# A change to a kernel

A Trainium2 kernel in raw Bass. Each change is traced through the code before it is run; then its result is given, and at the end why.

## The inputs

From the reference program:

~~~python
kernel_name = 'mk_lm_tower_d1_tok_ids256_r4_ffdf00'
~~~

The reference program's inputs, by name, type and shape:

~~~text
x: int32 [2, 2048]
mask_BS_i0_1: int32 [2, 2048]
itok_BS_0_299: int32 [2, 2048]
L0_tok_skill_w: float32 [21]
L0_tok_skill_b: float32 [21]
L0_tok_att_w: float32 [21]
L0_tok_att_b: float32 [21]
L0_tok_mast_w: float32 [22]
L0_tok_mast_b: float32 [22]
L0_tok_proj_w: float32 [64, 64]
L0_tok_proj_b: float32 [64]
L0_attn_W_in: float32 [256, 64]
L0_attn_conv_w: float32 [128, 128]
L0_attn_conv_b: float32 [128]
L0_attn_x_proj_w: float32 [2, 48, 128]
L0_attn_dt_w: float32 [2, 128, 16]
L0_attn_dt_b: float32 [2, 128]
L0_attn_A_logs: float32 [256, 16]
L0_attn_Ds: float32 [256]
L0_attn_ln_w: float32 [128]
L0_attn_ln_b: float32 [128]
L0_attn_W_out: float32 [64, 128]
L0_ffn_route_id: int32 [64]
L0_ffn_Wi: float32 [128, 64]
L0_ffn_bi: float32 [128]
L0_ffn_Wr: float32 [2, 16, 128, 128]
L0_ffn_br: float32 [2, 16, 128]
L0_ffn_Ws: float32 [2, 1, 128, 128]
L0_ffn_bs: float32 [2, 1, 128]
L0_ffn_Wo: float32 [64, 128]
L0_ffn_bo: float32 [64]
~~~

## The kernel

This version passes the check below. Parts that the changes do not touch are left out, as marked.

~~~python
from contextlib import ExitStack
import concourse.bass as bass
from concourse import mybir
F32 = mybir.dt.float32
BF16 = mybir.dt.bfloat16
I32 = mybir.dt.int32
U16 = mybir.dt.uint16
ALU = mybir.AluOpType
ACT = mybir.ActivationFunctionType
AX = mybir.AxisListType
ds = bass.ds
B, L = 2, 2048
NSK = 75
E = 64
DI = 128
K = 2
N = 16
R = 16
HID = 128
NX = 16
NL = 2
NR = 64
TG = B * L // NR
T = B * L
NC = T // 128
CB = L // 128
HC = 512
CQ = L // HC
NSEG = B * K * CQ
TB = HC // 128
PG = 32
NP = N // 2
NA = 2
CN = 4
CB_ = N // CN
NCR = 3
NPV = 3
NH = N // 2
NF = 4
FR = 3 * 3 * NF
BR = 96
EPS = 1e-5
XMAX = 39.0
Q = T // HC
# ... lines 45 to 57 stand in the diff
    k = r // CQ
    return b, k, b * CQ + (r if k == 0 else K * CQ - 1 - r)
def bursts(s):
    if s == 0:
        return {1: (0, 3), 3: (1, 0), 6: (1, 1), 9: (1, 2), 13: (1, 3)}
    return {n: (s + 1, i) for i, n in enumerate((0, 4, 8, 13))} if s + 1 < NSEG else {}
def copies(s):
    if s == 0:
        at = {(0, 2): (0, 0, 0, 0), (0, 3): (2, 2, 2, 2), (1, 0): (4, 4, 5, 5), (1, 1): (7, 7, 8, 8),
              (1, 2): (10, 10, 11, 11), (1, 3): (14, 14, 15, 15)}
    elif s + 1 < NSEG:
        at = {(s + 1, i): (4 * i + 2, 4 * i + 2, 4 * i + 3, 4 * i + 3) for i in range(4)}
# ... lines 70 to 76 stand in the diff
            return ctx.enter_context(nc.sbuf_tensor(name, shape, dt))
        def sem(name):
            return ctx.enter_context(nc.semaphore(name))
        ps = ctx.enter_context(nc.psum_tensor("ps", [128, 8, 512], F32))
        cf = sb("cf", [128, CFW])
        cbf = sb("cbf", [128, CBW], BF16)
# ... lines 83 to 94 left out
        wi_ = sb("wi_", [128, HID])
        si = sb("si", [HID, NL, HID])
        wo_ = sb("wo_", [HID, 128])
        brh = sb("brh", [BR, NL * HID], BF16)
        brp = sb("brp", [BR, NL * HID], BF16)
        rtb = sb("rtb", [BR, NR], I32)
        ohr = sb("ohr", [BR, NR], BF16)
        rt = sb("rt", [1, NR], I32)
        rtw = sb("rtw", [1, 4, NR])
        slot = sb("slot", [1, NR], I32)
        dsum = sb("dsum", [DI, 1])
        eps = sb("eps", [128, 1])
# ... lines 107 to 114 stand in the diff
        val = sb("val", [128, 3, NC])
        ss = sb("ss", [128, 3, NC])
        gram = sb("gram", [128, NF * NF])
        wpair = sb("wpair", [E, NF, NF])
        w2 = sb("w2", [E, FR])
        gx = sb("gx", [DI, FR])
        GC = 3 * 128
        g36 = sb("g36", [FR, GC], BF16)
# ... lines 123 to 129 stand in the diff
        dut = sb("dut", [128, 2, TB, DI])
        bd = sb("bd", [128, TB, N, PG])
# ... lines 132 to 134 left out
        NBIG = 2 * N * HC + NPV * 2 * HC + NCR * CN * HC
        big = sb("big", [128, NBIG])
# ... lines 137 to 151 stand in the diff
        dw = big[0:R, 16768:17024].rearrange("p (k d) -> p k d", k=K)
        br = big[0:BR, 17024:17280]
        brr = big[0:BR, 17280:17536]
        rest = big[:, 17536:17792].rearrange("p (v f) -> p v f", v=2)
        sq, rs, tt, hn, fa, fb = (hb[:, 0, 3 + 2 * w:5 + 2 * w, :] for w in range(6))
# ... lines 157 to 176 stand in the diff
        xz_ready, xz_done = sem("xz_ready"), sem("xz_done")
        x_ready, x_min, x_exp, x_ln, x_delta, x_du = (sem(n) for n in (
            "dt_ready", "dt_clamped", "dt_exp", "dt_ln", "delta", "du"))
        dut_ready, dut_copied, bt_ready, d_built = (sem(n) for n in (
            "du_t", "du_t_copied", "b_t", "b_diag"))
        c_ready, c_copied, carried = sem("c_rows"), sem("c_rows_copied"), sem("carried")
        c_stored = [sem(f"c_stored{q}") for q in range(Q)]
        c_loaded = [sem(f"c_spread{r}") for r in range(NCR)]
        b_ready, b_copied, b_copied_v, a_ready, scan_done = (sem(n) for n in (
            "b_ready", "b_copied", "b_copied_vector", "a_ready", "scan_done"))
        p_done, sum_done, y_taken = (sem(n) for n in (
            "p_done", "sum_done", "y_taken"))
        q_sq, q_var, q_ln, q_rs, q_t1, q_t, q_o = (sem(n) for n in (
            "y_squared", "y_var", "y_ln", "y_rstd", "y_scaled", "y_gated", "o_ready"))
        q_sq2, q_var2, q_ln2, q_rs2, q_hn, q_w, q_f0, q_l0, q_f1, q_l1, q_f2, q_wo, q_out = (
            sem(n) for n in ("h1_squared", "h1_var", "h1_ln", "h1_rstd", "h1_normed", "wi_ready", "f0_ready",
                             "l0_ready", "f1_ready", "l1_ready", "f2_ready", "wo_ready", "out_ready"))
        we_loaded = [[sem(f"experts_loaded{p}{half}") for half in range(2)] for p in range(2)]
        out_stored = sem("out_stored")
        W2, WDT = slice(0, FR), slice(FR, FR + K * DI)
        GX, GRAM = slice(WDT.stop, WDT.stop + FR), slice(WDT.stop + FR, WDT.stop + FR + NF * NF)
        def con(name, rows=128):
            a, b_ = CF[name]
            return cf[0:rows, a:b_]
# ... lines 201 to 203 left out
        def cb_view(ap):
            return ap.rearrange("p (b c) -> p c b", b=B)
# ... lines 206 to 215 left out
        def tokens(s):
            q = segment(s)[2]
            return slice(q * HC, (q + 1) * HC)
        def last(s):
            return HC - 1 if segment(s)[1] == 0 else 0
        def cbn(name, rows=128):
            a, b_ = CBF[name]
            return cbf[0:rows, a:b_]
# ... lines 224 to 235 stand in the diff
        dut_bank = [PB, YB] + [PB] * (NSEG - 2)
        bank_in, bank_var, bank_h1, bank_ffn = (0, 7), (1, 2), (3, 4), (5, 6)
# ... lines 238 to 240 left out
        def b_room(t, i, g):
            half = i // 2
            return hb[:, t % 2, half * NH:(half + 1) * NH, :].rearrange("p n (k t) -> p n k t", t=128)[
                :, :, 2 * (i % 2):2 * (i % 2) + 2, g * PG:(g + 1) * PG]
        block = ctx.enter_context(nc.Block())
# ... lines 246 to 267 stand in the diff
                    sp.wait_ge(c_copied, rows_copied(s))
                    sp.dma_start(crow[q], cst[:]).then_inc(c_stored[q], 16)
                    sp.wait_ge(c_stored[q], 16)
                for i in range(CB_):
                    blk = s * CB_ + i
                    opt_ge(sp, p_done, (blk - NCR + 1) * (CN // 2), blk >= NCR)
# ... lines 274 to 279 stand in the diff
                    experts(sp, 2 * qq + p + 2, p, 0)
                for p in range(2):
                    sp.wait_ge(q_out, 2 * qq + p + 1)
                    sp.dma_start(out[:, ds((2 * qq + p) * HC, HC)], z[0:E, ds((2 * qq + p) * HC, HC)]
                                 ).then_inc(out_stored, 16)
            for q in (Q - 2, Q - 1):
                sp.wait_ge(q_out, q + 1)
                sp.dma_start(out[:, q * HC:(q + 1) * HC], z[0:E, q * HC:(q + 1) * HC]).then_inc(out_stored, 16)
# ... lines 288 to 304 stand in the diff
                pool.tensor_tensor(du[:, s % 2, :], dl[:, s % 3, :], u[:, tokens(s)], ALU.mult).then_inc(x_du, 1)
            def pair(s, j):
                at = s * NP + j
                blk = s * CB_ + 2 * j // CN
                n = 2 * j % CN
                pool.wait_ge(c_loaded[blk % NCR], 16 * (blk // NCR + 1))
                opt_ge(pool, sum_done, 2 * (at - NPV + 1), at >= NPV)
                pool.wait_ge(scan_done, 2 * at + 2)
                pool.tensor_tensor(pv[:, at % NPV], hb[:, s % 2, 2 * j:2 * j + 2, :], cr[:, blk % NCR, n:n + 2, :],
                                   ALU.mult).then_inc(p_done, 1)
            gained(1)
            for s in range(NSEG):
                for j in range(NP):
# ... lines 318 to 323 stand in the diff
                    experts(pool, 2 * qq + p + 2, p, 1)
        @block.scalar
        def _(act):
# ... lines 327 to 337 stand in the diff
            act.wait_ge(set2, 1)
            act.activation(gx[:], ps[:, 7, GX], ACT.Copy).then_inc(set2_sb, 1)
            act.activation(gram[:], ps[:, 7, GRAM], ACT.Copy).then_inc(gram_sb, 1)
            act.wait_ge(s_late, 16 * 7)
            act.activation(na[:], al[:], ACT.Exp).then_inc(exp_a, 1)
            act.wait_ge(exp_a, 1)
            act.activation(na[:], na[:], ACT.Copy, scale=-1.0).then_inc(neg_a, 1)
            act.wait_ge(ss_ready, 4)
            act.activation(ss[:, 2, :], ss[:, 1, :], ACT.Ln).then_inc(rstd_ready, 1)
            act.wait_ge(rstd_ready, 1)
# ... lines 348 to 355 stand in the diff
                                   ).then_inc(xz_done, 1)
            act.preload_act_table_set("natural_log_exp_and_others")
# ... lines 358 to 362 left out
            def copy_c(s):
# ... lines 364 to 366 left out
                act.activation(cst[:], ps[0:K * N, c_bank[s], :], ACT.Copy).then_inc(c_copied, 1)
            def copy_dut(s):
                act.wait_ge(dut_ready, s + 1)
                opt_ge(act, b_ready, 4 * 4 * (s - 1), s > 1)
                act.activation(dut[:, s % 2].rearrange("p c d -> p (c d)"), ps[:, dut_bank[s], :], ACT.Copy
                               ).then_inc(dut_copied, 1)
            def copy_b(t, i, g):
# ... lines 374 to 377 left out
                act.activation(b_room(t, i, g), b_bank(g), ACT.Copy).then_inc(b_copied, 1)
            def carry_on(s, h):
                act.wait_ge(scan_done, s * N + NH * (h + 1))
                act.activation(carry[:, h * NH:(h + 1) * NH], hb[:, s % 2, h * NH:(h + 1) * NH, last(s + 1)], ACT.Copy
# ... lines 382 to 398 left out
            def early(n):
                for q in range(2):
                    step = n - 1 - q
                    if step == 0:
                        act.wait_ge(p_done, (NSEG - 1) * NP - 1)
                        act.wait_ge(carried, carries(NSEG - 1, 1))
# ... lines 405 to 429 left out
            act.wait_ge(neg_a, 1)
# ... lines 431 to 496 left out
            act.wait_ge(y_taken, taken(NSEG - 1))
# ... lines 498 to 513 left out
        @block.vector
        def _(dve):
# ... lines 516 to 586 stand in the diff
            dve.wait_ge(ss_ready, 1)
            dve.wait_ge(gram_sb, 1)
            dve.tensor_tensor(outg[:], outer[:], gram[:].unsqueeze(2).to_broadcast([128, NF * NF, NC]), ALU.mult
                              ).then_inc(ss_ready, 1)
            dve.wait_ge(ss_ready, 2)
            dve.tensor_reduce(ss[:, 0, :], outg[:].rearrange("p f c -> p c f"), AX.X, ALU.add).then_inc(ss_ready, 1)
            dve.wait_ge(ss_ready, 3)
            dve.tensor_scalar(ss[:, 1, :], ss[:, 0, :], 0.0, EPS, ALU.max, ALU.add).then_inc(ss_ready, 1)
            def in_parts(v, t0):
                fv = f2[:, v, :].rearrange("p (f c) -> p c f", f=NF)
                rv = rest[:, v, :].rearrange("p (f c) -> p c f", f=NF)
                def thrice(ap):
                    return ap.unsqueeze(2).to_broadcast([128, NC, 3, NF])
                dve.tensor_copy(parts[:, v, :, 0], thrice(fv)).then_inc(part_step, 1)
                dve.wait_ge(part_step, t0 + 1)
                dve.tensor_tensor(rv, fv, parts[:, v, :, 0, 0], ALU.subtract).then_inc(part_step, 1)
                dve.wait_ge(part_step, t0 + 2)
                dve.tensor_copy(parts[:, v, :, 1], thrice(rv)).then_inc(part_step, 1)
                dve.wait_ge(part_step, t0 + 3)
                dve.tensor_tensor(parts[:, v, :, 2], thrice(rv), parts[:, v, :, 1], ALU.subtract
                                  ).then_inc(part_step, 1)
            dve.wait_ge(rstd_ready, 2)
            dve.tensor_tensor(ftn, ft, ss[:, 0, :].unsqueeze(1).to_broadcast([128, NF, NC]), ALU.mult
                              ).then_inc(part_step, 1)
            dve.wait_ge(part_step, 1)
# ... lines 612 to 617 left out
            dve.wait_ge(s_late, 16 * 7)
            dve.tensor_tensor(dsum[:], chn("d0"), chn("d1"), ALU.add).then_inc(dsum_ready, 1)
            dve.wait_ge(dsum_ready, 1)
            dve.tensor_scalar(dcen[:], con("cen128"), dsum[:, 0:1], None, ALU.mult).then_inc(dcen_ready, 1)
            dve.tensor_reduce(pmean[:, 2:3], wou[:, 0:E], AX.X, ALU.add).then_inc(wou_step, 1)
            dve.wait_ge(wou_step, 1)
            dve.tensor_scalar(pmean[:, 3:4], pmean[:, 2:3], -1.0 / E, None, ALU.mult).then_inc(wou_step, 1)
            dve.wait_ge(wou_step, 2)
            dve.tensor_scalar(wou[:, E:2 * E], wou[:, 0:E], pmean[:, 3:4], None, ALU.add).then_inc(wou_step, 1)
            dve.tensor_copy(brh[:], br[:]).then_inc(bias_step, 1)
            dve.wait_ge(bias_step, 1)
            dve.scalar_tensor_tensor(brr[:], brh[:], con("mbr", BR)[:, 0:1], br[:], ALU.mult, ALU.add
                                     ).then_inc(bias_step, 1)
# ... lines 631 to 633 left out
            dve.scalar_tensor_tensor(brp[:], brh[:], con("mbr", BR)[:, 1:2], brr[:], ALU.mult, ALU.add
                                     ).then_inc(bias_step, 1)
            dve.tensor_scalar(ohr[:], rtb[:], con("eid", BR)[:, 0:1], con("eid", BR)[:, 1:2], ALU.is_equal, ALU.max
                              ).then_inc(bias_step, 1)
            dve.tensor_copy(rtw[:, 0, :], rt[:]).then_inc(route_step, 1)
            dve.wait_ge(route_step, 1)
            dve.tensor_scalar(rtw[:, 1, :], rtw[:, 0, :], 0.0, None, ALU.is_ge).then_inc(route_step, 1)
            dve.wait_ge(route_step, 2)
            dve.scalar_tensor_tensor(rtw[:, 2, :], rtw[:, 0, :], float(NX), rtw[:, 1, :], ALU.is_lt, ALU.mult
                                     ).then_inc(route_step, 1)
            dve.wait_ge(route_step, 3)
            dve.scalar_tensor_tensor(rtw[:, 3, :], rtw[:, 0, :], -float(NX), rtw[:, 2, :], ALU.add, ALU.mult
                                     ).then_inc(route_step, 1)
            dve.wait_ge(route_step, 4)
            dve.tensor_scalar(slot[:], rtw[:, 3, :], float(NX), None, ALU.add).then_inc(route_step, 1)
# ... lines 649 to 652 left out
            def clamped(s):
# ... lines 654 to 656 left out
                dve.tensor_scalar(xe[:], ps[:, dt_bank[s], :], chn(f"dt_b{k}"), XMAX,
                                  ALU.add, ALU.min).then_inc(x_min, 1)
            def delta(s):
                k = segment(s)[1]
                dve.wait_ge(x_ln, s + 1)
                dve.scalar_tensor_tensor(dl[:, s % 3, :], ps[:, dt_bank[s], :], chn(f"dt_b{k}"),
                                         xe[:], ALU.add, ALU.max).then_inc(x_delta, 1)
            def diagonal(s, i):
                dve.wait_ge(bt_ready, s + 1)
                opt_ge(dve, b_ready, 4 * (4 * (s - 1) + 3 + i // 2), s > 0)
                dve.tensor_tensor(bd[:, i], ps[:, SB_, i * N:(i + 1) * N].unsqueeze(2).to_broadcast([128, N, PG]),
                                  con("id32").unsqueeze(1).to_broadcast([128, N, PG]), ALU.mult).then_inc(d_built, 1)
# ... lines 669 to 671 left out
            def scan(s, n):
# ... lines 673 to 676 left out
                half = n // NH
                if n % NH == 0:
                    dve.wait_ge(b_copied, copied(s, 2 * half + 1, 4))
# ... lines 680 to 686 left out
            def early(n):
                for q in range(2):
                    step = n - 1 - q
                    if step == 4:
                        dve.wait_ge(q_rs, q + 1)
                        dve.scalar_tensor_tensor(tt[:, q, :], u[:, q * HC:(q + 1) * HC], chn("ln_w"), rs[:, q, :],
                                                 ALU.mult, ALU.mult).then_inc(q_t1, 1)
                    elif step == 5:
                        dve.wait_ge(q_t1, q + 1)
                        dve.scalar_tensor_tensor(tt[:, q, :], tt[:, q, :], chn("ln_b"), z[:, q * HC:(q + 1) * HC],
                                                 ALU.add, ALU.mult).then_inc(q_t, 1)
# ... lines 698 to 706 left out
            dve.tensor_tensor(du[:, 0, :], dl[:, 0, :], u[:, tokens(0)], ALU.mult).then_inc(x_du, 1)
# ... lines 708 to 732 left out
            def gated(qq):
                for p in range(2):
                    q = 2 * qq + p
                    dve.wait_ge(q_rs, q + 1)
                    dve.scalar_tensor_tensor(tt[:, p, :], u[:, ds(q * HC, HC)], chn("ln_w"), rs[:, p, :],
                                             ALU.mult, ALU.mult).then_inc(q_t1, 1)
                for p in range(2):
                    q = 2 * qq + p
                    dve.wait_ge(q_t1, q + 1)
                    dve.scalar_tensor_tensor(tt[:, p, :], tt[:, p, :], chn("ln_b"), z[:, ds(q * HC, HC)],
                                             ALU.add, ALU.mult).then_inc(q_t, 1)
            def normed(qq):
                for p in range(2):
                    dve.wait_ge(q_rs2, 2 * qq + p + 1)
                    dve.tensor_tensor(hn[E:128, p, :], ps[E:128, bank_h1[p], :], rs[E:128, p, :], ALU.mult
                                      ).then_inc(q_hn, 1)
            def result(qq):
                for p in range(2):
                    q = 2 * qq + p
                    h = z[0:E, ds(q * HC, HC)]
                    dve.wait_ge(q_wo, q + 1)
                    dve.scalar_tensor_tensor(h, ps[0:E, bank_ffn[p], :], chn("bo", E), h, ALU.add, ALU.add
# ... lines 755 to 757 left out
                normed(qq + 1)
                result(qq)
# ... lines 760 to 789 stand in the diff
            for k in range(K):
# ... lines 791 to 814 stand in the diff
                                     parts[:, v, 8 * c0 + i].rearrange("p i j f -> p (i j f)"), cbn("ident"))
# ... lines 816 to 822 stand in the diff
            for w in range(2):
                wt = g36[:, 128 + w * DI:128 + (w + 1) * DI]
                for i in range(Q):
# ... lines 826 to 830 left out
                    if w * Q + i in (3, 5, 7, 9):
                        c0 = (w * Q + i - 3) // 2
                        pe.wait_ge(part_step, 9)
# ... lines 834 to 874 left out
            def burst(t, i):
# ... lines 876 to 879 left out
                pe.wait_ge(dut_copied, t + 2 if i == 3 and 0 < t < NSEG - 1 else t + 1)
                pe.wait_ge(d_built, t * TB + 2 * (i % 2) + 2)
                ns = slice(i // 2 * NH, (i // 2 + 1) * NH)
                for k in range(2):
                    blk = 2 * (i % 2) + k
# ... lines 885 to 898 left out
            def add_up(s, j):
                at = s * NP + j
                pe.wait_ge(p_done, at + 1)
# ... lines 902 to 927 left out
            def early(n):
                for q in range(2):
                    step = n - 1 - q
                    if step == 1:
                        pe.wait_ge(q_sq, q + 1)
                        pe.matmul(ps[:, early_var[q], :], con("one128"), sq[:, q, :], start=True, stop=True
# ... lines 934 to 940 left out
                    elif step == 8:
                        pe.wait_ge(q_sq2, q + 1)
                        pe.matmul(ps[:, early_var[q], :], con("one64")[E:128, :], sq[E:128, q, :],
# ... lines 944 to 948 left out
            def layer(l, qq, p):
                q = 2 * qq + p
                src, ready, done = ((fa, q_f0, q_l0), (fb, q_f1, q_l1))[l]
                bank = bank_ffn[p]
                if l == 0:
                    if not isinstance(qq, int) or qq > 0:
                        pe.wait_ge(q_out, q - 1)
                    for half in range(2):
                        pe.wait_ge(we_loaded[p][half], 16 * (GQ // 2) * (qq + 1))
                pe.wait_ge(ready, q + 1)
                pe.matmul(ps[:, bank, :].rearrange("p (g t) -> p g t", t=TG), brp[:, l * HID:(l + 1) * HID],
                          ohr[:, ds(q * GQ, GQ)].unsqueeze(2).to_broadcast([BR, GQ, TG]), start=True, stop=False)
                for g in range(GQ):
                    m = pe.matmul(ps[:, bank, g * TG:(g + 1) * TG], we[:, p * GQ + g, l, :],
                                  src[:, p, g * TG:(g + 1) * TG], start=False, stop=(g == GQ - 1))
# ... lines 964 to 993 left out
            for s in range(NSEG):
                for n in range(N):
# ... lines 996 to 1003 left out
                    if n == 10 and s + 2 < NSEG:
                        b_t(s + 2)
                    if n == (9 if s == 0 else 8) and s + 2 < NSEG and segment(s + 2)[1] == 0:
# ... lines 1007 to 1009 left out
                    if n == 11 and s + 2 < NSEG:
                        du_t(s + 2)
                    if s == NSEG - 1:
                        early(n)
            for j in range(NP - 2, NP):
                add_up(NSEG - 1, j)
# ... lines 1016 to 1023 left out
def constants():
    import numpy as np
    cf = np.zeros((128, CFW), np.float32)
    def put(name, a):
        cf[:a.shape[0], CF[name][0]:CF[name][0] + a.shape[1]] = a
# ... lines 1029 to 1038 stand in the diff
    put("m36", part_masks(np.arange(FR) // NF % 3))
    r = np.arange(BR)
# ... lines 1041 to 1052 stand in the diff
    from concourse.bass_utils import run_bass_kernel_spmd as _run
    x = {n: np.asarray(v) for n, v in inputs.items()}
    a = {n[8:]: v for n, v in x.items() if n.startswith("L0_attn_")}
    f = {n[7:]: v for n, v in x.items() if n.startswith("L0_ffn_")}
    t = {n[7:]: v for n, v in x.items() if n.startswith("L0_tok_")}
    f32 = np.float32
    def toks(v):
# ... lines 1060 to 1066 stand in the diff
    m[0:n0, 3], m[n0:n1, 3], m[n1:E, 3] = t["skill_b"], t["att_b"], t["mast_b"]
    m[E, 3] = 1.0
    xp = a["x_proj_w"]
    bb = np.concatenate([f["br"].transpose(1, 0, 2), f["bs"].transpose(1, 0, 2)], 0).reshape(NX + 1, NL * HID)
# ... lines 1071 to 1077 stand in the diff
        "projt": np.pad(np.concatenate([t["proj_w"].T, t["proj_b"][None]], 0), ((0, 0), (0, 128 - E))),
        "wint": a["W_in"].T, "convt": a["conv_w"].T,
        "xbt": xp[:, R:R + N].transpose(2, 0, 1), "xct": xp[:, R + N:].transpose(2, 0, 1).reshape(DI, K * N),
        "xdt": xp[:, :R].transpose(1, 0, 2), "dtw": a["dt_w"].transpose(2, 0, 1),
        "alog": a["A_logs"].reshape(K, DI, N).transpose(1, 0, 2).reshape(DI, K * N),
        "wout": np.pad(a["W_out"].T, ((0, 0), (0, 128 - E))), "wit": np.pad(f["Wi"].T, ((128 - E, 0), (0, 0))),
        "ws": f["Ws"][:, 0].transpose(2, 0, 1), "wo": np.pad(f["Wo"].T, ((0, 0), (0, 128 - E))),
        "wr": f["Wr"].transpose(1, 3, 0, 2), "brb": np.tile(np.pad(bb, ((0, 31 - NX), (0, 0))), (3, 1)),
        "route": route, "routeb": np.tile(route, (BR, 1)),
    }
    arrays = {n: np.ascontiguousarray(v) for n, v in arrays.items()}
    nc = _bacc.Bacc("TRN2", target_bir_lowering=False, num_devices=1)
    args = [nc.dram_tensor(n, v.shape, mybir.dt.from_np(v.dtype), kind="ExternalInput").ap()
            for n, v in arrays.items()]
    args.append(nc.dram_tensor("wsum", (NX + 1, HID, NL, HID), F32, kind="Internal").ap())
    args.append(nc.dram_tensor("crow", (Q, K * N, HC), F32, kind="Internal").ap())
    args.append(nc.dram_tensor("h_t", (E, T), F32, kind="ExternalOutput").ap())
    bass_lm_tower(nc, *args)
    r = _run(nc, [arrays], core_ids=[0])
    return np.ascontiguousarray(r.results[0]["h_t"].T).reshape(B, L, E)
~~~

## The check

Each version is built for the chip and then run in the instruction-level simulator with its race detector on. The run must end, and the outputs must be finite and agree with the reference within bounds. A version can fail by a data race, a semaphore race, a deadlock, NaN or inf, wrong values, a read of memory that it has not written, or a refusal by the build. The simulator fills memory that was never written with NaN and refuses most reads of bytes that still belong to an earlier tile.

## Change 1, to the kernel above

~~~diff
--- before.py
+++ after.py
@@ -45,13 +45,13 @@
 GQ = HC // TG
 CF = {}
 _at = 0
-for _n, _w in (("iota", NSK), ("ident", 128), ("tri", 128), ("cen128", 128), ("one128", 128), ("one64", 128),
-               ("m36", 2), ("mbr", 2), ("eid", 2), ("indf", CB * CB), ("id32", PG)):
+for _n, _w in (("iota", NSK), ("iotap", 1), ("ident", 128), ("cen128", 128), ("one128", 128), ("one64", 128),
+               ("m36", 2), ("mbr", 2), ("eid", 2), ("id32", PG)):
     CF[_n] = (_at, _at + _w)
     _at += _w
 CFW = _at
-CBF = {"tri": (0, 128), "ind": (128, 128 + CB * CB), "ident": (128 + CB * CB, 256 + CB * CB)}
-CBW = 256 + CB * CB
+CBF = {"tri": (0, 128), "ident": (128, 256)}
+CBW = 256
 CHN = ["conv_b", "dt_b0", "dt_b1", "d0", "d1", "ln_w", "ln_b", "bi", "bo"]
 def segment(s):
     b, r = divmod(s, K * CQ)
@@ -70,7 +70,7 @@
     else:
         at = {}
     return [(n, t, i, g) for (t, i), steps in at.items() for g, n in enumerate(steps)]
-def bass_lm_tower(nc, tok, consts, constb, cmask, chan, tokm, projt, wint, convt, xbt, xct, xdt, dtw, alog, wout, wit,
+def bass_lm_tower(nc, tok, tokrow, consts, constb, chan, tokm, projt, wint, convt, xbt, xct, xdt, dtw, alog, wout, wit,
                   ws, wo, wr, brb, route, routeb, wsum, crow, out):
     with ExitStack() as ctx:
         def sb(name, shape, dt=F32):
@@ -107,8 +107,6 @@
         ysv = sb("ysv", [DI, CQ - 1, HC])
         tk = sb("tk", [128, 2, NC], I32)
         tf = sb("tf", [128, 2, NC])
-        tot = sb("tot", [CB, B * NSK], BF16)
-        totr = sb("totr", [CB, B * NSK])
         f2 = sb("f2", [128, 2, NF * NC])
         ft = f2[:, 0, :].rearrange("p (f c) -> p f c", f=NF)
         ftn = f2[:, 1, :].rearrange("p (f c) -> p f c", f=NF)
@@ -123,7 +121,6 @@
         f36 = sb("f36", [FR, T], BF16)
         u = sb("u", [DI, T])
         z = sb("z", [DI, T])
-        wall = z[:].rearrange("p (x l j) -> p x l j", x=NX, l=NL)
         dcen = sb("dcen", [DI, DI])
         dl = sb("dl", [DI, 3, HC])
         du = sb("du", [DI, 2, HC])
@@ -137,15 +134,19 @@
         hb = big[:, 0:2 * N * HC].rearrange("p (r n t) -> p r n t", r=2, n=N)
         pv = big[:, 2 * N * HC:NBIG - NCR * CN * HC].rearrange("p (r n t) -> p r n t", r=NPV, n=2)
         cr = big[:, NBIG - NCR * CN * HC:NBIG].rearrange("p (r n t) -> p r n t", r=NCR, n=CN)
-        oh = big[:, 0:1200].bitcast(BF16).rearrange("p (c b s) -> p c b s", c=CB, b=B)
-        ohq = big[:, 1200:3600].rearrange("p (c b s) -> p c b s", c=CB, b=B)
-        prod = big[:, 3600:8400].rearrange("p (w c b s) -> p w c b s", w=2, c=CB, b=B)
+        qrow = big[:, 0:T].bitcast(I32)
+        oh = big[:, 4096:5296].bitcast(BF16).rearrange("p (c b s) -> p c b s", c=CB, b=B)
+        eq = big[:, 5296:7344].bitcast(BF16).rearrange("p (c t) -> p c t", c=NC)
         f36n = big[0:FR, 8400:10448].bitcast(BF16)
+        oht = big[0:NSK, 13648:15696].bitcast(BF16)
+        vr = big[:, 12624:12688].bitcast(BF16).rearrange("p (c v) -> p c v", v=4)
+        pp = big[0:NSK, 12688:12768].bitcast(BF16).rearrange("p (b c v) -> p b c v", b=B, v=5)
+        rem = big[:, 12768:12864].rearrange("p (v c) -> p v c", v=3)
+        prs = big[0:NSK, 12864:12928].rearrange("p (v b c) -> p v b c", v=2, b=B)
+        wall = big[:, 19456:23552].rearrange("p (x l j) -> p x l j", x=NX, l=NL)
         parts = big[:, 10448:11600].bitcast(BF16).rearrange("p (v c i j f) -> p v c i j f", v=2, c=NC, i=3, j=3)
         outer = big[:, 11600:12112].rearrange("p (f c) -> p f c", c=NC)
         outg = big[:, 12112:12624].rearrange("p (f c) -> p f c", c=NC)
-        cm = big[0:CB, 12624:13648].bitcast(BF16)
-        cmf = big[0:CB, 13648:15696]
         gwr = big[0:FR, 15696:15696 + GC]
         gwh = big[0:FR, 15696 + GC:15696 + 2 * GC].bitcast(BF16).rearrange("p (r c) -> p r c", r=2)
         xd = big[0:R, 16512:16768].rearrange("p (k d) -> p k d", k=K)
@@ -157,20 +158,22 @@
         fc = hb[:, 0, 0:2, :]
         wes = sb("wes", [HID, 2 * GQ * NL * HID])
         we = wes[:].rearrange("p (r l j) -> p r l j", r=2 * GQ, l=NL)
-        s_tok, s_con, s_cm, s_w, s_late = (sem(n) for n in (
-            "tok_loaded", "consts_loaded", "cmask_loaded", "weights_loaded", "late_loaded"))
+        s_tok, s_con, s_w, s_late = (sem(n) for n in (
+            "tok_loaded", "consts_loaded", "weights_loaded", "late_loaded"))
+        s_row = [sem(f"tokrow_loaded{b}") for b in range(B)]
         s_iota = sem("iota_loaded")
         s_cb, s_si, s_wall, wall_summed, wsum_stored = (sem(n) for n in (
             "constb_loaded", "shared_loaded", "experts_in", "experts_summed", "experts_stored"))
-        cmf_ready, neg_a, exp_a = sem("cmf_ready"), sem("neg_a"), sem("exp_a")
+        neg_a, exp_a = sem("neg_a"), sem("exp_a")
         proj_c, set1, set1_sb, set2, set2_sb, set3 = (sem(n) for n in (
             "proj_centred", "setup1", "setup1_copied", "setup2", "setup2_copied", "setup3"))
         g_step, bias_step, route_step, dsum_ready, dcen_ready, si_ready = (sem(n) for n in (
             "g_step", "bias_step", "route_step", "dsum_ready", "dcen_ready", "si_ready"))
         pair_ready, gram_ready, gram_sb, wou_step = (sem(n) for n in (
             "pair_ready", "gram_ready", "gram_copied", "wou_step"))
-        tok_f, onehot, onehot_r, tot_ready, tot_sb, cum_ready, cum_used = (sem(n) for n in (
-            "tok_float", "onehot", "onehot_r", "totals", "totals_copied", "cum_ready", "cum_used"))
+        tok_f, onehot, onehot_t, tri_ready, values, equal, before, split, looked = (sem(n) for n in (
+            "tok_float", "onehot", "onehot_t", "tri_ready", "values", "equal", "counts_before", "counts_split",
+            "looked_up"))
         feat, ss_ready, rstd_ready = (sem(n) for n in ("features", "ss_ready", "rstd_ready"))
         eps_set = sem("eps_set")
         part_step, fts_ready, fts_copied = (sem(n) for n in ("part_step", "parts_t", "parts_t_copied"))
@@ -224,12 +227,13 @@
         def opt_ge(eng, s, v, ok):
             if ok:
                 eng.wait_ge(s, v)
+        def expert(eng, q, p, g):
+            e = eng.value_load(slot[0:1, ds(q * GQ + g, 1)], min_val=0, max_val=NX)
+            eng.dma_start(we[:, p * GQ + g, :, :], wsum[ds(e, 1)].rearrange("o i l j -> i (o l) j")
+                          ).then_inc(we_loaded[p][g // (GQ // 2)], 16)
         def experts(eng, q, p, half):
             for i in range(GQ // 2):
-                g = half * (GQ // 2) + i
-                e = eng.value_load(slot[0:1, ds(q * GQ + g, 1)], min_val=0, max_val=NX)
-                eng.dma_start(we[:, p * GQ + g, :, :], wsum[ds(e, 1)].rearrange("o i l j -> i (o l) j")
-                              ).then_inc(we_loaded[p][half], 16)
+                expert(eng, q, p, half * (GQ // 2) + i)
         YB, AB, PB, SB_ = 0, 1, 1 + NA, 7
         dt_bank = [AB, AB + 1] + [SB_] * (NSEG - 2)
         c_bank = [YB] + [SB_] * (NSEG - 1)
@@ -246,22 +250,21 @@
         @block.sync
         def _(sp):
             sp.dma_start(tk[:], tok).then_inc(s_tok, 16)
-            sp.dma_start(cf[:, 0:NSK], consts[:, 0:NSK]).then_inc(s_iota, 16)
+            sp.dma_start(cf[:, 0:NSK + 1], consts[:, 0:NSK + 1]).then_inc(s_iota, 16)
+            sp.dma_start(qrow[:, 0:L], tokrow[:, 0:L].partition_broadcast(128)).then_inc(s_row[0], 16)
             sp.dma_start(cbf[:], constb.bitcast(BF16)).then_inc(s_cb, 16)
-            sp.dma_start(cm[:], cmask.bitcast(BF16)).then_inc(s_cm, 16)
-            sp.dma_start(cf[:, NSK:CFW], consts[:, NSK:CFW]).then_inc(s_con, 16)
+            sp.dma_start(qrow[:, L:T], tokrow[:, L:T].partition_broadcast(128)).then_inc(s_row[1], 16)
+            sp.dma_start(cf[:, NSK + 1:CFW], consts[:, NSK + 1:CFW]).then_inc(s_con, 16)
             sp.dma_start(si[:], ws).then_inc(s_si, 16)
             for dst, src in ((al, alog), (wou, wout), (wi_, wit), (wo_, wo), (br, brb), (rtb, routeb), (rt, route)):
                 sp.dma_start(dst[:], src).then_inc(s_late, 16)
             sp.dma_start(wall, wr.rearrange("x i l j -> i x l j")).then_inc(s_wall, 16)
             sp.wait_ge(si_ready, 1)
-            sp.wait_ge(wall_summed, 1)
+            sp.wait_ge(wall_summed, 4)
             sp.dma_start(wsum[0:NX].rearrange("x i l j -> i x l j"), wall).then_inc(wsum_stored, 16)
             sp.dma_start(wsum[NX], si[:]).then_inc(wsum_stored, 16)
             sp.wait_ge(route_step, 5)
             sp.wait_ge(wsum_stored, 32)
-            for q in range(2):
-                experts(sp, q, q, 0)
             for s in range(NSEG):
                 _, k, q = segment(s)
                 if k == 0:
@@ -274,6 +277,9 @@
                     src = crow[q, k * N + i * CN:k * N + (i + 1) * CN, :].rearrange("n t -> (n t)")
                     sp.dma_start(cr[:, blk % NCR].rearrange("p n t -> p (n t)"), src.partition_broadcast(128)
                                  ).then_inc(c_loaded[blk % NCR], 16)
+                    if NSEG // 2 <= s < NSEG // 2 + 2 * GQ // CB_:
+                        e = blk - NSEG // 2 * CB_
+                        expert(sp, e // GQ, e // GQ, e % GQ)
             with sp.Fori(0, Q // 2 - 1) as qq:
                 for p in range(2):
                     sp.wait_ge(q_l1, 2 * qq + p + 1)
@@ -288,17 +294,19 @@
             sp.wait_ge(out_stored, 16 * Q)
         @block.gpsimd
         def _(pool):
-            pool.wait_ge(s_cm, 16)
-            pool.tensor_copy(cmf[:], cm[:]).then_inc(cmf_ready, 1)
-            pool.wait_ge(s_con, 16)
+            pool.wait_ge(s_iota, 16)
+            for i in range(4):
+                pool.wait_ge(s_row[i // 2], 16)
+                cols = slice(i * T // 4, (i + 1) * T // 4)
+                pool.tensor_scalar(oht[:, cols], qrow[0:NSK, cols], con("iotap", NSK), None, ALU.is_equal
+                                   ).then_inc(onehot_t, 1)
+            pool.wait_ge(part_step, 9)
             pool.wait_ge(si_ready, 1)
             pool.wait_ge(s_wall, 16)
-            pool.tensor_tensor(wall, wall, si[:].unsqueeze(1).to_broadcast([HID, NX, NL, HID]), ALU.add
-                               ).then_inc(wall_summed, 1)
-            pool.wait_ge(route_step, 5)
-            pool.wait_ge(wsum_stored, 32)
-            for q in range(2):
-                experts(pool, q, q, 1)
+            for i in range(4):
+                w = wall[:, i * NX // 4:(i + 1) * NX // 4]
+                pool.tensor_tensor(w, w, si[:].unsqueeze(1).to_broadcast([HID, NX // 4, NL, HID]), ALU.add
+                                   ).then_inc(wall_summed, 1)
             def gained(s):
                 pool.wait_ge(x_delta, s + 1)
                 opt_ge(pool, dut_ready, s - 1, s > 1)
@@ -318,6 +326,8 @@
                     pair(s, j)
                     if j == (3 if s == 0 else 2) and s + 2 < NSEG:
                         gained(s + 2)
+            pool.wait_ge(route_step, 5)
+            pool.wait_ge(wsum_stored, 32)
             with pool.Fori(0, Q // 2 - 1) as qq:
                 for p in range(2):
                     pool.wait_ge(q_l1, 2 * qq + p + 1)
@@ -327,11 +337,9 @@
             for dst, src in ((tm, tokm), (pt, projt), (win, wint), (cvt, convt), (xb, xbt), (xc, xct), (xd, xdt),
                              (dw, dtw), (ch, chan)):
                 act.dma_start(dst[:], src).then_inc(s_w, 16)
-            act.wait_ge(tot_ready, 1)
-            act.activation(tot[:], ps[0:CB, 0, 0:B * NSK], ACT.Copy).then_inc(tot_sb, 1)
+            act.wait_ge(s_cb, 16)
+            act.activation(ps[:, 5, 0:128], cbn("tri"), ACT.Copy).then_inc(tri_ready, 1)
             act.preload_act_table_set("natural_log_exp_and_others")
-            act.wait_ge(tot_ready, 2)
-            act.activation(totr[:], ps[0:CB, 0, 256:256 + B * NSK], ACT.Copy).then_inc(tot_sb, 1)
             act.wait_ge(set1, 1)
             act.activation(w2[:], ps[0:E, 7, W2], ACT.Copy).then_inc(set1_sb, 1)
             act.activation(wdt[:], ps[:, 7, WDT].rearrange("p (k d) -> p k d", k=K), ACT.Copy).then_inc(set1_sb, 1)
@@ -348,8 +356,6 @@
             act.activation(ss[:, 0, :], ss[:, 2, :], ACT.Exp, scale=-0.5).then_inc(rstd_ready, 1)
             act.preload_act_table_set("silu_and_others")
             for w, (dst, bias) in enumerate(((u, chn("conv_b")), (z, 0.0))):
-                if w == 1:
-                    act.wait_ge(wsum_stored, 32)
                 for i in range(Q):
                     act.wait_ge(xz_ready, w * Q + i + 1)
                     act.activation(dst[:, i * HC:(i + 1) * HC], ps[:, 4 + i % 4, :], ACT.Silu, bias=bias
@@ -516,71 +522,93 @@
             dve.memset(eps[:], EPS).then_inc(eps_set, 1)
             dve.wait_ge(s_tok, 16)
             dve.tensor_copy(tf[:], tk[:]).then_inc(tok_f, 1)
+            dve.wait_ge(tok_f, 1)
+            dve.tensor_scalar(val[:, 0, :], tf[:, 0, :], 0.0, None, ALU.is_ge).then_inc(feat, 1)
+            dve.wait_ge(feat, 1)
+            dve.scalar_tensor_tensor(ft[:, 3, :], tf[:, 0, :], float(NSK), val[:, 0, :], ALU.is_lt, ALU.mult
+                                     ).then_inc(feat, 1)
+            dve.wait_ge(feat, 2)
+            dve.tensor_copy(vr[:, :, 3], ft[:, 3, :]).then_inc(values, 1)
+            dve.tensor_tensor(rem[:, 0, :], tf[:, 1, :], ft[:, 3, :], ALU.mult).then_inc(values, 1)
+            dve.wait_ge(values, 2)
+            dve.tensor_copy(vr[:, :, 2], rem[:, 0, :]).then_inc(values, 1)
+            dve.wait_ge(values, 3)
+            dve.tensor_tensor(rem[:, 1, :], rem[:, 0, :], vr[:, :, 2], ALU.subtract).then_inc(values, 1)
+            dve.wait_ge(values, 4)
+            dve.tensor_copy(vr[:, :, 1], rem[:, 1, :]).then_inc(values, 1)
+            dve.wait_ge(values, 5)
+            dve.tensor_tensor(vr[:, :, 0], rem[:, 1, :], vr[:, :, 1], ALU.subtract).then_inc(values, 1)
             dve.wait_ge(s_iota, 16)
-            dve.wait_ge(tok_f, 1)
             iot = con("iota").unsqueeze(1).unsqueeze(1).to_broadcast([128, CB, B, NSK])
             qv = cb_view(tf[:, 0, :]).unsqueeze(3).to_broadcast([128, CB, B, NSK])
-            rv = cb_view(tf[:, 1, :]).unsqueeze(3).to_broadcast([128, CB, B, NSK])
             dve.tensor_tensor(oh, iot, qv, ALU.is_equal).then_inc(onehot, 1)
-            dve.wait_ge(onehot, 1)
-            dve.tensor_tensor(ohq, oh, rv, ALU.mult).then_inc(onehot_r, 1)
-            def counts(w, i):
-                n = min(3, CB - 3 * i)
-                dve.wait_ge(cum_ready, 6 * w + i + 1)
-                dve.tensor_tensor(prod[:, w, 3 * i:3 * i + n].rearrange("p c b s -> p (c b s)"),
-                                  ps[:, 1 + i, 0:n * B * NSK],
-                                  oh[:, 3 * i:3 * i + n].rearrange("p c b s -> p (c b s)"), ALU.mult
-                                  ).then_inc(cum_used, 1)
-            for i in range(6):
-                counts(0, i)
+            dve.memset(pp, 0.0).then_inc(split, 1)
+            def same(c):
+                dve.scalar_tensor_tensor(eq[:, c, :], qrow[:, c * 128:(c + 1) * 128], tf[:, 0, c:c + 1],
+                                         ps[:, 5, 0:128], ALU.is_equal, ALU.mult).then_inc(equal, 1)
+            dve.wait_ge(tri_ready, 1)
+            dve.wait_ge(s_row[0], 16)
+            for c in range(CB):
+                same(c)
             dve.wait_ge(s_w, 16 * 9)
             dve.tensor_reduce(pmean[0:E + 1, 0:1], pt[:, 0:E], AX.X, ALU.add).then_inc(proj_c, 1)
             dve.wait_ge(proj_c, 1)
             dve.tensor_scalar(pmean[0:E + 1, 1:2], pmean[0:E + 1, 0:1], -1.0 / E, None, ALU.mult).then_inc(proj_c, 1)
             dve.wait_ge(proj_c, 2)
             dve.tensor_scalar(pt[:, E:2 * E], pt[:, 0:E], pmean[0:E + 1, 1:2], None, ALU.add).then_inc(proj_c, 1)
-            dve.wait_ge(cum_used, 6)
-            dve.tensor_reduce(cb_view(ft[:, 1, :]), prod[:, 0], AX.X, ALU.add).then_inc(feat, 1)
-            dve.tensor_scalar(val[:, 0, :], tf[:, 0, :], 0.0, None, ALU.is_ge).then_inc(feat, 1)
-            dve.wait_ge(feat, 2)
-            dve.scalar_tensor_tensor(ft[:, 3, :], tf[:, 0, :], float(NSK), val[:, 0, :], ALU.is_lt, ALU.mult
-                                     ).then_inc(feat, 1)
-            dve.wait_ge(feat, 3)
-            dve.tensor_tensor(ft[:, 0, :], tf[:, 0, :], ft[:, 3, :], ALU.mult).then_inc(feat, 1)
+            ahead = ps[0:NSK, 2, 0:4 * NC].rearrange("p (b c v) -> p b c v", b=B, v=4)[:, :, 1:CB]
+            ppc = pp[:, :, 1:CB]
+            dve.wait_ge(before, 1)
+            dve.wait_ge(split, 1)
+            dve.tensor_copy(ppc[:, :, :, 0], ahead[:, :, :, 3]).then_inc(split, 1)
+            dve.tensor_reduce(prs[:, 0, :, 1:CB], ahead[:, :, :, 0:3], AX.X, ALU.add).then_inc(split, 1)
+            dve.wait_ge(split, 2)
+            dve.tensor_tensor(ppc[:, :, :, 1], ahead[:, :, :, 3], ppc[:, :, :, 0], ALU.subtract).then_inc(split, 1)
+            dve.wait_ge(split, 3)
+            dve.tensor_copy(ppc[:, :, :, 2], prs[:, 0, :, 1:CB]).then_inc(split, 1)
+            dve.wait_ge(split, 5)
+            dve.tensor_tensor(prs[:, 1, :, 1:CB], prs[:, 0, :, 1:CB], ppc[:, :, :, 2], ALU.subtract
+                              ).then_inc(split, 1)
+            dve.wait_ge(split, 6)
+            dve.tensor_copy(ppc[:, :, :, 3], prs[:, 1, :, 1:CB]).then_inc(split, 1)
+            dve.wait_ge(split, 7)
+            dve.tensor_tensor(ppc[:, :, :, 4], prs[:, 1, :, 1:CB], ppc[:, :, :, 3], ALU.subtract).then_inc(split, 1)
             dve.wait_ge(set1_sb, 1)
             dve.tensor_tensor(wpair[:], w2[:, 0:NF].unsqueeze(2).to_broadcast([E, NF, NF]),
                               w2[:, 0:NF].unsqueeze(1).to_broadcast([E, NF, NF]), ALU.mult).then_inc(pair_ready, 1)
-            counts(1, 0)
-            counts(1, 1)
-            dve.tensor_scalar(val[:, 0, :], ft[:, 1, :], 1.0, None, ALU.max).then_inc(feat, 1)
-            dve.wait_ge(feat, 5)
-            dve.reciprocal(val[:, 1, :], val[:, 0, :]).then_inc(feat, 1)
-            counts(1, 2)
-            dve.wait_ge(s_con, 16)
-            dve.wait_ge(s_si, 16)
-            dve.tensor_tensor(si[:], si[:], con("ident").unsqueeze(1).to_broadcast([HID, NL, HID]), ALU.add
-                              ).then_inc(si_ready, 1)
-            counts(1, 3)
-            dve.wait_ge(cum_used, 9)
-            dve.tensor_reduce(cb_view(val[:, 2, :])[:, 0:9], prod[:, 1, 0:9], AX.X, ALU.add).then_inc(feat, 1)
+            dve.wait_ge(s_row[1], 16)
+            for c in range(CB, NC):
+                same(c)
+            dve.tensor_tensor(ft[:, 0, :], tf[:, 0, :], ft[:, 3, :], ALU.mult).then_inc(feat, 1)
             gp = ps[0:FR, 0, 0:GC]
             dve.wait_ge(set3, 1)
             dve.tensor_copy(gwh[:, 0, :], gp).then_inc(g_step, 1)
             dve.wait_ge(g_step, 1)
             dve.scalar_tensor_tensor(gwr[:], gwh[:, 0, :], con("m36", FR)[:, 0:1], gp, ALU.mult, ALU.add
                                      ).then_inc(g_step, 1)
-            counts(1, 4)
             dve.wait_ge(g_step, 2)
             dve.tensor_copy(gwh[:, 1, :], gwr[:]).then_inc(g_step, 1)
             dve.wait_ge(g_step, 3)
             dve.scalar_tensor_tensor(g36[:], gwh[:, 1, :], con("m36", FR)[:, 1:2], gwr[:], ALU.mult, ALU.add
                                      ).then_inc(g_step, 1)
-            counts(1, 5)
-            dve.wait_ge(cum_used, 12)
-            dve.tensor_reduce(cb_view(val[:, 2, :])[:, 9:CB], prod[:, 1, 9:CB], AX.X, ALU.add).then_inc(feat, 1)
-            dve.wait_ge(feat, 8)
+            dve.wait_ge(s_con, 16)
+            dve.wait_ge(s_si, 16)
+            dve.tensor_tensor(si[:], si[:], con("ident").unsqueeze(1).to_broadcast([HID, NL, HID]), ALU.add
+                              ).then_inc(si_ready, 1)
+            got = ps[:, 1, 0:9 * NC].rearrange("p (c v) -> p c v", v=9)
+            dve.wait_ge(looked, 2)
+            dve.tensor_reduce(ft[:, 1, :], got[:, :, 3:6], AX.X, ALU.add).then_inc(feat, 1)
+            dve.tensor_reduce(rem[:, 1, :], got[:, :, 0:3], AX.X, ALU.add).then_inc(feat, 1)
+            dve.tensor_reduce(rem[:, 2, :], got[:, :, 6:9], AX.X, ALU.add).then_inc(feat, 1)
+            dve.wait_ge(feat, 4)
+            dve.tensor_scalar(val[:, 0, :], ft[:, 1, :], 1.0, None, ALU.max).then_inc(feat, 1)
+            dve.wait_ge(feat, 6)
+            dve.tensor_tensor(val[:, 2, :], rem[:, 1, :], rem[:, 2, :], ALU.add).then_inc(feat, 1)
+            dve.wait_ge(feat, 7)
+            dve.reciprocal(val[:, 1, :], val[:, 0, :]).then_inc(feat, 1)
+            dve.wait_ge(feat, 9)
             dve.tensor_tensor(ft[:, 2, :], val[:, 2, :], val[:, 1, :], ALU.mult).then_inc(feat, 1)
-            dve.wait_ge(feat, 9)
+            dve.wait_ge(feat, 10)
             dve.tensor_tensor(outer[:].rearrange("p (f g) c -> p f g c", f=NF),
                               ft.unsqueeze(2).to_broadcast([128, NF, NF, NC]),
                               ft.unsqueeze(1).to_broadcast([128, NF, NF, NC]), ALU.mult).then_inc(ss_ready, 1)
@@ -760,30 +788,28 @@
             result(Q // 2 - 1)
         @block.tensor
         def _(pe):
-            def totals(data, ones, col):
-                for i in range(CB):
-                    m = pe.matmul(ps[0:CB, 0, col:col + B * NSK], ones[:, i * CB:(i + 1) * CB],
-                                  data[:, i].rearrange("p b s -> p (b s)"), start=(i == 0), stop=(i == CB - 1))
-                m.then_inc(tot_ready, 1)
-            def counts(w, g):
-                t_in, m_in, data, before = ((cbn("tri"), cm, oh, tot), (con("tri"), cmf, ohq, totr))[w]
-                if w == 1:
-                    pe.wait_ge(cum_used, g + 1)
-                for i in range(3 * g, min(3 * g + 3, CB)):
-                    dst = ps[:, 1 + g, (i % 3) * B * NSK:(i % 3 + 1) * B * NSK]
-                    pe.matmul(dst, t_in, data[:, i].rearrange("p b s -> p (b s)"), start=True, stop=False)
-                    m = pe.matmul(dst, m_in[:, i * 128:(i + 1) * 128], before[:], start=False, stop=True)
-                m.then_inc(cum_ready, 1)
-            pe.wait_ge(s_cb, 16)
+            pe.wait_ge(values, 6)
             pe.wait_ge(onehot, 1)
-            totals(oh, cbn("ind"), 0)
-            pe.wait_ge(s_cm, 16)
-            pe.wait_ge(tot_sb, 1)
-            for g in range(6):
-                counts(0, g)
-            pe.wait_ge(s_con, 16)
-            pe.wait_ge(onehot_r, 1)
-            totals(ohq, con("indf"), 256)
+            for b in range(B):
+                for c in range(CB - 1):
+                    at = b * CB + c
+                    m = pe.matmul(ps[0:NSK, 2, 4 * (at + 1):4 * (b + 1) * CB].rearrange("p (c v) -> p c v", v=4),
+                                  oh[:, c, b, :], vr[:, at, :].unsqueeze(1).to_broadcast([128, CB - 1 - c, 4]),
+                                  start=(c == 0), stop=(c == CB - 2))
+            m.then_inc(before, 1)
+            def count(c):
+                pe.wait_ge(equal, c + 1)
+                pe.matmul(ps[:, 1, 9 * c:9 * c + 4], eq[:, c, :], vr[:, c, :], start=True, stop=True)
+            def look_up(b):
+                pe.wait_ge(split, 8)
+                for c in range(b * CB, (b + 1) * CB):
+                    if c % (CB // 2) == 0:
+                        pe.wait_ge(onehot_t, c // (CB // 2) + 1)
+                    m = pe.matmul(ps[:, 1, 9 * c + 4:9 * c + 9], oht[:, c * 128:(c + 1) * 128], pp[:, b, c % CB, :],
+                                  start=True, stop=True)
+                m.then_inc(looked, 1)
+            for c in range(CB):
+                count(c)
             pe.wait_ge(s_w, 16 * 9)
             pe.wait_ge(proj_c, 3)
             pe.matmul(ps[0:E, 7, W2], pt[:, E:2 * E], tm[:], start=True, stop=True)
@@ -791,24 +817,20 @@
                 at = WDT.start + k * DI
                 m = pe.matmul(ps[:, 7, at:at + DI], xd[:, k, :], dw[:, k, :], start=True, stop=True)
             m.then_inc(set1, 1)
-            pe.wait_ge(tot_sb, 2)
-            pe.wait_ge(cmf_ready, 1)
-            counts(1, 0)
-            counts(1, 1)
             pe.wait_ge(set1_sb, 2)
             pe.wait_ge(pair_ready, 1)
             pe.matmul(ps[:, 7, GX], win[:, 0:DI], w2[:], start=True, stop=True)
             pe.matmul(ps[:, 7, GRAM], con("one64", E), wpair[:].rearrange("p f g -> p (f g)"),
                       start=True, stop=True).then_inc(set2, 1)
-            counts(1, 2)
-            counts(1, 3)
+            look_up(0)
+            for c in range(CB, NC):
+                count(c)
             pe.wait_ge(set2_sb, 1)
             pe.matmul(ps[0:FR, 0, 0:128], tm[:], pt[:], start=True, stop=True)
             pe.matmul(ps[0:FR, 0, 128:128 + DI], gx[:], cvt[:], start=True, stop=True)
             pe.matmul(ps[0:FR, 0, 128 + DI:128 + 2 * DI], w2[:], win[:, DI:2 * DI], start=True, stop=True
                       ).then_inc(set3, 1)
-            counts(1, 4)
-            counts(1, 5)
+            look_up(1)
             def parts_t(v, c0):
                 for i in range(8):
                     m = pe.transpose(ps[0:FR, c0, :].bitcast(BF16)[:, i * 128:(i + 1) * 128],
@@ -816,7 +838,7 @@
                 m.then_inc(fts_ready, 1)
             pe.wait_ge(part_step, 5)
             pe.wait_ge(g_step, 4)
-            pe.wait_ge(cum_used, 12)
+            pe.wait_ge(s_cb, 16)
             pe.wait_ge(gram_sb, 1)
             for c0 in range(4):
                 parts_t(1, c0)
@@ -1029,10 +1051,11 @@
     i = np.arange(128)
     eye = np.eye(128, dtype=np.float32)
     put("ident", eye)
-    put("tri", (i[:, None] <= i[None, :]).astype(np.float32))
+    tri = (i[:, None] <= i[None, :]).astype(np.float32)
     put("cen128", eye - np.float32(1 / DI))
     put("one128", np.full((128, 128), 1 / DI, np.float32))
     put("one64", np.full((128, 128), 1 / E, np.float32))
+    put("iotap", i[:, None].astype(np.float32))
     put("iota", np.tile(np.arange(NSK, dtype=np.float32), (128, 1)))
     def part_masks(part):
         return np.stack([-1.0 * (part >= 1), -1.0 * (part >= 2)], 1).astype(np.float32)
@@ -1041,12 +1064,8 @@
     put("mbr", part_masks(r // 32))
     e = r % 32
     put("eid", np.stack([np.where(e < NX, e, -1e9), 1.0 * (e == NX)], 1).astype(np.float32))
-    put("indf", np.tile(np.eye(CB, dtype=np.float32).reshape(1, -1), (128, 1)))
     put("id32", (i[:, None] % PG == np.arange(PG)[None, :]).astype(np.float32))
-    cm = (np.arange(CB)[:, None, None] < np.arange(CB)[None, :, None]) * np.ones((1, 1, 128))
-    cb = np.concatenate([cf[:, slice(*CF[n])] for n in ("tri", "indf", "ident")], 1)
-    one = 0x3F80
-    return cf, (cb * one).astype(np.uint16), (cm.reshape(CB, CB * 128) * one).astype(np.uint16)
+    return cf, (np.concatenate([tri, eye], 1) * 0x3F80).astype(np.uint16)
 def kernel(**inputs):
     import numpy as np
     import concourse.bacc as _bacc
@@ -1060,7 +1079,7 @@
         return v.reshape(B, CB, 128).transpose(2, 0, 1).reshape(128, NC)
     def col(v):
         return np.concatenate([v, np.zeros(128 - v.shape[0], f32)])
-    cf, cb, cm = constants()
+    cf, cb = constants()
     m = np.zeros((E + 1, NF), f32)
     n0, n1 = t["skill_w"].shape[0], t["skill_w"].shape[0] + t["att_w"].shape[0]
     m[0:n0, 0], m[n0:n1, 1], m[n1:E, 2] = t["skill_w"], t["att_w"], t["mast_w"]
@@ -1071,7 +1090,7 @@
     route = f["route_id"].reshape(1, NR)
     arrays = {
         "tok": np.stack([toks(x["x"]), toks(x["mask_BS_i0_1"])], 1),
-        "consts": cf, "constb": cb, "cmask": cm,
+        "tokrow": x["x"].reshape(1, T), "consts": cf, "constb": cb,
         "chan": np.stack([a["conv_b"], a["dt_b"][0], a["dt_b"][1], a["Ds"][:DI], a["Ds"][DI:], a["ln_w"], a["ln_b"],
                           f["bi"], col(f["bo"])], 1),
         "tokm": np.tile(m, (1, FR // NF)),
~~~

### Trace

1. Diff by hunk.
- Constants: `iotap` is added at column 75 of `cf`; `tri`, `indf` and the bf16 `ind` go, and CBW becomes 256.
- `cmask` goes and `tokrow` comes in. `tot`, `totr`, `cm`, `cmf`, `ohq` and `prod` go. `wall` moves from `z` to big[19456:23552]. `qrow`, `oh`, `eq`, `oht`, `vr`, `pp`, `rem` and `prs` are laid in `big`.
- Semaphores: s_cm, cmf_ready, onehot_r, tot_* and cum_* go; s_row[2], onehot_t, tri_ready, values, equal, before, split and looked come.
- `expert` is split out of `experts`. SP loads the first experts inside the segment loop, and Pool keeps only its Fori loads.
- SP loads: iota is 76 columns, followed by row 0, constb, row 1, then the rest of `cf` under `s_con`. `wall_summed` is waited to 4.
- Pool builds `oht` in four pieces and sums `wall` in four; its `s_con` wait goes.
- ACT copies tri to PSUM bank 5; its `wsum_stored` wait before `z` goes.
- DVE: new count and rating chain. The `s_con` wait moves below the g_step chain.
- PE: `totals`/`counts` are replaced by prefix sums (bank 2), `count` and `look_up` (bank 1). Its waits on s_cm, s_con and tot_sb go.
- Host: constants and arrays follow.

2. Space and overlaps in `big`. qrow is 0..4096, oh 4096..5296 (2400 bf16 = 16·2·75), eq 5296..7344 (4096 bf16), vr 12624..12688, pp 12688..12768 (160 bf16), rem to 12864, prs to 12928, oht 13648..15696. None overlap each other or f36n, parts, outer, outg, gwr. `wall` is 4096 wide over cr slots 0 and 1. The first cr load follows `sp.wait_ge(wsum_stored, 32)`, so the stores have finished reading it.

3. Prefix sums. For b=0, c=0 the output is bank 2 columns 4..64 with start; c=7 writes columns 32..64; c=14 writes columns 60..64 with stop. b=1 starts at column 68 after b=0 has finished, so clearing the bank's bits costs nothing. Column group c=0 is never written, and `[:, :, 1:CB]` never reads it; `pp` there is zero by the memset.

4. Counter chains. `values`: vr3 1, rem0 2, vr2 3, rem1 4, vr1 5, vr0 6; PE waits 6. `split`: memset 1, copy 2, reduce 3, then 4, 5, 6, 7, 8; PE waits 8. `feat`: 1, 2, ft0 3, ft1 4, rem1 5, rem2 6, max 7, sum 8, reciprocal 9, ft2 10; `outer` waits 10. Each read has its producer behind it.

5. Arithmetic. In `got`, columns 3, 4, 5 are own-chunk count, high and low prior count; 0..2 and 6..8 are rating parts. The reductions 3:6, 0:3 and 6:9 match. Invalid ids carry vr3 = 0 and rem0 = 0. `look_up` waits onehot_t 1, 2, 3, 4 at c = 0, 8, 16, 24, matching Pool's 1024-column pieces.

6. Bank 5: ACT writes fp32 tri from bf16, gated by `s_cb`; DVE waits tri_ready. PE's next printed bank 5 use comes after part_step 5, behind all 32 `same` calls. `scalar_tensor_tensor` has one PSUM input, which is legal. Bank 1 is read by DVE only after looked 2, and PE matmuls complete in order.

7. Experts. s = 8..11 gives e = 0..15, so each we_loaded[p][half] gets 4·16 = 64, as `layer` waits for qq=0. Pool's Fori loads wait q_l1, which lies after PE's wait for 64, so the two queues' increments are ordered.

8. The removed `s_con` waits. Who now protects cf[:, 76:CFW]? On PE, the set2 group runs `pe.matmul(ps[:, 7, GRAM], con("one64", E), ...)`. Its preceding waits are values 6, onehot 1, equal up to 16, s_w 144, proj_c 3, set1_sb 2, pair_ready 1. The old stream had `pe.wait_ge(s_con, 16)` before `totals(ohq...)`; it is gone.

9. Is there an order through another engine? pair_ready comes from DVE, which has waited s_tok, s_iota, tri_ready, s_row[0], s_w, before and set1_sb. set1_sb comes from ACT, which has waited s_cb and set1. proj_c, values and equal are DVE ones covered already. None carries s_con. The constant load is `sp.dma_start(cf[:, NSK + 1:CFW], ...)`, issued after both rows. The DMA page of the Trainium skill says completion is not FIFO per issuing engine; in any case every load waited for on the SP queue is issued earlier than this one. So the read of one64 has no order against the DMA write.

10. DVE has the same gap. `dve.scalar_tensor_tensor(gwr[:], gwh[:, 0, :], con("m36", FR)[:, 0:1], ...)` and the g36 line stand above `dve.wait_ge(s_con, 16)`. They follow set3, from PE, which never waited s_con, and s_row[1], issued before it. These reads are unordered too. The `ident` add for `si` is below the wait and is covered.

11. Could the late read find bytes not yet written instead? The remaining `cf` columns are a small load issued early, while PE reaches GRAM after many dependent steps, so the data has probably landed. What is missing is the order, on every schedule.

12. Remaining places. `con("iotap", NSK)` is within the s_iota load. Pool waits part_step 9, which DVE reaches with no need of wall_summed, so no cycle appears. `tokrow[:, 0:L].partition_broadcast(128)` takes a 2-D source where the older use takes 1-D; the Trainium skill does not say how shapes are matched, so a small build risk stays.

13. Weighing: the new counting arithmetic and its counters hold. The certain fault is that the `cf` DMA under s_con is unordered with PE's read of one64 and, after it, DVE's reads of m36. The race detector is expected to report the first; a read of bytes not yet written, from a late load, is possible but less likely, and a build refusal less likely still. Forecast: a data race on `cf`.

Verdict before the run: it fails with a data race (chance of passing: 5 in 100).

### Result

The version failed with a data race.

~~~text
RaceCondition: Single-core race (core 0)
READ(cf) without proper synchronization with prior op WRITE(cf) that updates consts_loaded to 16, but this READ only waited on consts_loaded >= 0. The prior op is SDMA packets on HWDGE queue of SP (qSPDynamicHW) engines 0,1,2,3,4,5,6,7,8,9,10,11,12,13,14,15 (#5 on engine 0).
Prior Instruction I-57 :  SP DMACopy out=[dt.float32@cf_set+76:[[626, 128], [1, 550]]] in=[dt.float32@consts_set+76:[[626, 128], [1, 550]]] queue=qSPDynamicHW mode=Copy oob_is_err=True cce_op=AluOpType.bypass single_packet=False ant_dge_precooked=True  update:S[consts_loaded]+=16
Current Instruction I-4077 :  PE Matmult out=[dt.float32@ps_set+3912:[[4096, 128], [1, 16]]] in=[dt.float32@wpair_set:[[16, 64], [1, 16]], dt.float32@cf_set+460:[[626, 64], [1, 128]]] start_tensor_calc=True stop_tensor_calc=True tile_size=(64, 128) tile_position=(0, 0)  update:S[setup2]++1
~~~

## Trying a fix

Steps 8 and 9 found this: I-4077 is PE's GRAM matmul reading cf columns 460 to 587, con("one64", E), while I-57 is SP's load of columns 76 to 625 under s_con. PE needs its own wait; step 10's m36 reads on DVE need theirs earlier.

~~~diff
--- before.py
+++ after.py
@@ -582,4 +582,5 @@
             dve.tensor_tensor(ft[:, 0, :], tf[:, 0, :], ft[:, 3, :], ALU.mult).then_inc(feat, 1)
             gp = ps[0:FR, 0, 0:GC]
+            dve.wait_ge(s_con, 16)
             dve.wait_ge(set3, 1)
             dve.tensor_copy(gwh[:, 0, :], gp).then_inc(g_step, 1)
@@ -592,5 +593,4 @@
             dve.scalar_tensor_tensor(g36[:], gwh[:, 1, :], con("m36", FR)[:, 1:2], gwr[:], ALU.mult, ALU.add
                                      ).then_inc(g_step, 1)
-            dve.wait_ge(s_con, 16)
             dve.wait_ge(s_si, 16)
             dve.tensor_tensor(si[:], si[:], con("ident").unsqueeze(1).to_broadcast([HID, NL, HID]), ALU.add
@@ -820,4 +820,5 @@
             pe.wait_ge(set1_sb, 2)
             pe.wait_ge(pair_ready, 1)
+            pe.wait_ge(s_con, 16)
             pe.matmul(ps[:, 7, GX], win[:, 0:DI], w2[:], start=True, stop=True)
             pe.matmul(ps[:, 7, GRAM], con("one64", E), wpair[:].rearrange("p f g -> p (f g)"),
~~~

PE waits for the full 16 of s_con before its first printed constant read, and DVE before both m36 reads; the later ident read stays covered. SP issues that load before any wait of its own, so no cycle arises and no count changes. The remaining risk is a fault that the first race hid, in the second half of look_up, the moved wall or the expert loads, whose counters recount correctly. Chance of passing: 84 in 100.

The patched version stopped with an error in the simulator.

~~~text
RuntimeError: Attempt to update semaphore #201 experts_loaded01 in software dma but it must start at 0 and instead its value is 64
~~~

### A second try, on top of the first

The race on cf is gone; the first try's cause held, and it hid a second fault. The message names experts_loaded01, we_loaded[0][1], at 64 when a software DMA first updates it. The diff's SP loop sends e = 0..15 through expert, and e = 4..7 gives 4·16 = 64 there. Pool's first DMA on it then comes in the Fori, through experts(pool, 2 * qq + p + 2, p, 1). The Trainium skill's DMA page asks for 0 at first DMA use. we_loaded[1][1] has the same fault by e = 12..15. SP's first loads need semaphores of their own. With one per p, each we_first[p] reaches 8·16 = 128, and we_loaded counts only Fori loads, 64·qq by pair qq. Giving those loads back to Pool would undo part of the change.

~~~diff
--- before.py
+++ after.py
@@ -196,4 +196,5 @@
                              "l0_ready", "f1_ready", "l1_ready", "f2_ready", "wo_ready", "out_ready"))
         we_loaded = [[sem(f"experts_loaded{p}{half}") for half in range(2)] for p in range(2)]
+        we_first = [sem(f"experts_first{p}") for p in range(2)]
         out_stored = sem("out_stored")
         W2, WDT = slice(0, FR), slice(FR, FR + K * DI)
@@ -228,11 +229,11 @@
             if ok:
                 eng.wait_ge(s, v)
-        def expert(eng, q, p, g):
+        def expert(eng, q, p, g, loaded):
             e = eng.value_load(slot[0:1, ds(q * GQ + g, 1)], min_val=0, max_val=NX)
             eng.dma_start(we[:, p * GQ + g, :, :], wsum[ds(e, 1)].rearrange("o i l j -> i (o l) j")
-                          ).then_inc(we_loaded[p][g // (GQ // 2)], 16)
+                          ).then_inc(loaded, 16)
         def experts(eng, q, p, half):
             for i in range(GQ // 2):
-                expert(eng, q, p, half * (GQ // 2) + i)
+                expert(eng, q, p, half * (GQ // 2) + i, we_loaded[p][half])
         YB, AB, PB, SB_ = 0, 1, 1 + NA, 7
         dt_bank = [AB, AB + 1] + [SB_] * (NSEG - 2)
@@ -280,5 +281,5 @@
                     if NSEG // 2 <= s < NSEG // 2 + 2 * GQ // CB_:
                         e = blk - NSEG // 2 * CB_
-                        expert(sp, e // GQ, e // GQ, e % GQ)
+                        expert(sp, e // GQ, e // GQ, e % GQ, we_first[e // GQ])
             with sp.Fori(0, Q // 2 - 1) as qq:
                 for p in range(2):
@@ -977,6 +978,7 @@
                     if not isinstance(qq, int) or qq > 0:
                         pe.wait_ge(q_out, q - 1)
-                    for half in range(2):
-                        pe.wait_ge(we_loaded[p][half], 16 * (GQ // 2) * (qq + 1))
+                        for half in range(2):
+                            pe.wait_ge(we_loaded[p][half], 16 * (GQ // 2) * qq)
+                    pe.wait_ge(we_first[p], 16 * GQ)
                 pe.wait_ge(ready, q + 1)
                 pe.matmul(ps[:, bank, :].rearrange("p (g t) -> p g t", t=TG), brp[:, l * HID:(l + 1) * HID],
~~~

Only Pool now updates we_loaded[p][1], so it is 0 at its first software DMA. PE waits for 128 on we_first[p], and later pairs also for 64·qq on each half, after which q_l1 still orders the next overwrite. The risks are two more semaphores and a use of we_loaded in a left-out line. A further hidden fault near the end is possible. Chance of passing: 86 in 100.

The patched version passed the check.

The run confirms both repairs together; no run tested each semaphore split alone, and the patched version was not run on a chip. It cures both faults. SP still issues the first loads in its segment loop. The price is two semaphores. PE's `s_con` wait also holds the `GX` matmul, which reads no `cf`. Half 0 could have kept `we_loaded[p][0]`, since SP alone updates it.

## Why change 1 failed

A read is safe behind the full completion count of the load, waited for ahead of the read by the reading engine, or by another engine ahead of the increment that the reader waits on, directly or through others; only the full 16 means that the data has landed. PE's `pe.wait_ge(s_con, 16)` ahead of `totals(ohq, con("indf"), 256)` gave that order to `GRAM`, and change 1 deleted it.

The second rule is that a semaphore of a software DMA starts at 0 at its first use by one. Before the change Pool made its own first loads by `experts(pool, q, q, 1)`, so no SP load counted on `we_loaded[p][1]`.

On a chip the first fault could do harm too, since nothing holds PE back. A late load would give stale constants, though the timing probably hides it (not run).

The trace in hindsight. The forecast of a data race on `cf` was right. Steps 8 and 9 decided it: the missing `s_con` wait before `GRAM`, then the test that no other engine carries that order.

Step 7 counted the 64 on each half rightly and looked at the order between the two queues, but did not ask what value Pool's first software DMA finds on the semaphore. That was the second fault, which the race hid.

Recounted and holding: bank 2 columns 4..64, 32..64, 60..64 and 68; `feat` to 10; `split` to 8; segments 8..11 giving e = 0..15.

Step 10 found a second gap, DVE's `m36` reads. In the patched version PE waits for `s_con` before `set3`, and DVE waits on `set3`, so the reads would be ordered even without DVE's moved wait, and the first try was wrong that they need it.

Step 11's "has probably landed" is a guess. Step 12's doubt about the shape of `tokrow` is settled, as the build went through. Step 6 rests partly on left-out PE lines.

To carry over. When a change deletes a block of matmuls together with its wait on a constants load, list every later read of those constants on each engine and find for each a wait chain back to that load's full semaphore count. When it moves DMAs to another queue, check also that each semaphore a software DMA updates is still 0 at its first use there.
